# A change to a kernel

A Trainium2 kernel in Tile for eight cores. Each change is traced through the code before it is run; then its result is given, and at the end why.

## The inputs

From the reference program:

~~~python
kernel_name = 'mk_seq_preln_d1_jaxref_r8_c805de'
~~~

The reference program's inputs, by name, type and shape, before any split over the cores:

~~~text
L0_attn_x: bfloat16 [8, 512, 128]
L0_attn_ln0_g: bfloat16 [128]
L0_attn_ln0_b: bfloat16 [128]
L0_attn_ln1_g: bfloat16 [128]
L0_attn_ln1_b: bfloat16 [128]
L0_attn_time_decay: bfloat16 [128]
L0_attn_time_first: bfloat16 [128]
L0_attn_tm_k: bfloat16 [128]
L0_attn_tm_v: bfloat16 [128]
L0_attn_tm_r: bfloat16 [128]
L0_attn_Wk: bfloat16 [128, 128]
L0_attn_Wv: bfloat16 [128, 128]
L0_attn_Wr: bfloat16 [128, 128]
L0_attn_Wo: bfloat16 [128, 128]
L0_attn_cm_k: bfloat16 [128]
L0_attn_cm_r: bfloat16 [128]
L0_attn_Wck: bfloat16 [128, 512]
L0_attn_Wcv: bfloat16 [512, 128]
L0_attn_Wcr: bfloat16 [128, 128]
L0_ffn_ln1_g: bfloat16 [128]
L0_ffn_ln1_b: bfloat16 [128]
L0_ffn_ln2_g: bfloat16 [128]
L0_ffn_ln2_b: bfloat16 [128]
L0_ffn_Wq: bfloat16 [128, 128]
L0_ffn_Wk: bfloat16 [128, 128]
L0_ffn_Wv: bfloat16 [128, 128]
L0_ffn_Wo: bfloat16 [128, 128]
L0_ffn_Wg: bfloat16 [128, 8]
L0_ffn_W1: bfloat16 [8, 128, 512]
L0_ffn_b1: bfloat16 [8, 512]
L0_ffn_W2: bfloat16 [8, 512, 128]
L0_ffn_b2: bfloat16 [8, 128]
~~~

## The kernel

This version passes the check below. Lines that stand in the diff are not repeated here, as marked.

~~~python
import concourse.bass as bass
import concourse.tile as tile
from concourse import mybir
from concourse.masks import make_identity
from concourse.libnrt import PhysicalAddress, get_dma_mask_from_physical, logical_to_physical_core_id
F32 = mybir.dt.float32
BF = mybir.dt.bfloat16
HF = mybir.dt.float16
ACT = mybir.ActivationFunctionType
ALU = mybir.AluOpType
T, C, FF, E, H = 512, 128, 512, 8, 16
EPS = 1e-5
SHIFT = 40.0
def input_shard_spec():
    return {"L0_attn_x": (("core_a", "core_b", "hbm"), None, None)}
def kernel(tc, ins, outs):
    nc = tc.nc
    V, S, G, P = nc.vector, nc.scalar, nc.gpsimd, nc.tensor
    A = lambda n: ins["L0_attn_" + n]
    Fn = lambda n: ins["L0_ffn_" + n]
    out = outs[0]
    with tc.sbuf_pool(name="w", bufs=1) as wp, tc.sbuf_pool(name="a", bufs=1) as ap:
        def wt(shape, dt=BF, name=None):
            return wp.tile(shape, dt, name=name)
        def at(shape, dt=BF, name=None):
            return ap.tile(shape, dt, name=name)
        S.preload_act_table_set("natural_log_exp_and_others")
        xtok = at([128, 4, 128], BF, "xtok")
        names = [("a", "ln0_g"), ("a", "ln0_b"), ("a", "tm_k"), ("a", "tm_v"), ("a", "tm_r"),
                 ("a", "time_decay"), ("a", "time_first")]
        names2 = [("a", "ln1_g"), ("a", "ln1_b"), ("a", "cm_k"), ("a", "cm_r"),
                  ("f", "ln1_g"), ("f", "ln1_b"), ("f", "ln2_g"), ("f", "ln2_b")]
        NV, NV2 = len(names), len(names2)
        vrow = wt([NV, 128], BF, "vrow")
        vrow2 = wt([NV2, 128], BF, "vrow2")
        src = {sn: (A(sn[1]) if sn[0] == "a" else Fn(sn[1])) for sn in names + names2}
        nc.sync.dma_start(out=xtok[:].rearrange("p (f k) c -> p f k c", f=2), in_=A("x")[0].rearrange("(f p k) c -> p f k c", f=2, k=2))
        for i in range(NV):
            (nc.sync if i % 2 else nc.scalar).dma_start(out=vrow[i:i + 1, :], in_=src[names[i]][:].unsqueeze(0))
        ident = wt([128, 128], BF, "ident")
        make_identity(nc, ident[:])
        def load(name, src, shape, eng):
            t = wt(shape, BF, name)
            eng.dma_start(out=t[:], in_=src)
            return t
        wk = load("wk", A("Wk")[:], [128, 128], nc.scalar)
        wv = load("wv", A("Wv")[:], [128, 128], nc.sync)
        wr = load("wr", A("Wr")[:], [128, 128], nc.sync)
        wo = load("wo", A("Wo")[:], [128, 128], G)
        for i in range(NV2):
            (nc.sync if i % 2 else G).dma_start(out=vrow2[i:i + 1, :], in_=src[names2[i]][:].unsqueeze(0))
        wck = load("wck", A("Wck")[:], [128, 512], nc.sync)
        wcr = load("wcr", A("Wcr")[:], [128, 128], G)
        wcv = load("wcv", A("Wcv")[:].rearrange("(c p) d -> p c d", p=128), [128, 4, 128], nc.sync)
        fq = load("fq", Fn("Wq")[:], [128, 128], nc.sync)
        fk = load("fk", Fn("Wk")[:], [128, 128], nc.sync)
        fv = load("fv", Fn("Wv")[:], [128, 128], nc.sync)
        fo = load("fo", Fn("Wo")[:], [128, 128], nc.sync)
        fg = load("fg", Fn("Wg")[:], [128, 8], nc.sync)
        b2 = load("b2", Fn("b2")[:], [8, 128], nc.sync)
        b1r = load("b1r", Fn("b1")[:].rearrange("e (c p) -> (e c) p", p=128), [32, 128], nc.sync)
        w1 = load("w1", Fn("W1")[:].rearrange("e d f -> d e f"), [128, 8, 512], nc.sync)
        w2 = load("w2", Fn("W2")[:].rearrange("e (c p) d -> p e c d", p=128), [128, 8, 4, 128], nc.sync)
        identh = wt([128, 128], HF, "identh")
        cm = wt([128, 128], BF, "cm")
        jm = wt([128, 128], BF, "jm")
        G.memset(jm[:], 1.0 / 128)
        eps1 = wt([128, 1], F32, "eps1")
        G.memset(eps1[:], EPS)
        eps2 = wt([128, 1], F32, "eps2")
        G.memset(eps2[:], EPS * EPS)
# ... lines 72 to 78 stand in the diff
        b1t = wt([128, 32], F32, "b1t")
        ctxT = at([128, 512], HF, "ctxT")
        xmT = at([128, 512], HF, "xmT")
        xl2 = at([128, 512], HF, "xl2")
        qT = at([128, 512], HF, "qT")
# ... lines 84 to 92 stand in the diff
                V.bn_stats(out=st0[:, n, :], in_=xtok[:, n, :])
            for n in range(4):
                V.bn_aggr(out=mv0[:, n, :], in_=st0[:, n, :])
            lr0 = at([128, 2, 4], F32, "lr0")
            r0 = at([128, 2, 4], F32, "r0")
            S.activation(out=lr0[:, 0, :], in_=mv0[:, :, 1], func=ACT.Ln, bias=eps2[:], scale=1.0 + EPS)
            S.activation(out=lr0[:, 1, :], in_=mv0[:, :, 1], func=ACT.Ln, bias=eps1[:], scale=1.0)
            S.activation(out=r0[:], in_=lr0[:], func=ACT.Exp, scale=-0.5)
            V.tensor_copy(out=identh[:], in_=ident[:])
            pv = ps((128, 8), BF)
            P.transpose(pv[:, :NV], vrow[:], ident[:NV, :NV])
# ... lines 104 to 113 stand in the diff
                    n = 2 * f + k
                    V.tensor_scalar(out=xbt[:, n, :], in0=xtok[:, n, :], scalar1=mv0[:, n, 0:1],
                                    scalar2=r0[:, 0, n:n + 1], op0=ALU.subtract, op1=ALU.mult)
# ... lines 117 to 134 stand in the diff
                P.matmul(pt, lhsT=wa, rhs=hv(x, f, 2), start=True, stop=False)
                P.matmul(pt, lhsT=wb, rhs=hv(x, f, 1), start=False, stop=True)
            pp = at([128, 512], F32, "pp")
            ar = at([128, 4, 512], HF, "ar")
            gg = at([128, 512], F32, "gg")
            G.memset(ar[:, 0, 0:1], 0.0)
            G.memset(gg[:, 0:1], 0.0)
            ku = at([128, 512], F32, "ku")
            e1 = at([128, 512], F32, "e1")
            e2 = at([128, 512], HF, "e2")
            ff = at([128, 2, 512], HF, "ff")
            vb = at([128, 512], HF, "vb")
            sr = at([128, 512], F32, "sr")
            srh = at([128, 512], HF, "srh")
            ab = at([128, 2, 514], HF, "ab")
            G.memset(ab[:, :, 0:2], 0.0)
            ev = at([128, 512], HF, "ev")
            fv2 = at([128, 512], HF, "fv2")
            den = at([128, 512], HF, "den")
            ld = at([128, 512], F32, "ld")
            rd = at([128, 512], HF, "rd")
            num = at([128, 512], HF, "num")
            rwkv = at([128, 512], HF, "rwkv")
# ... lines 158 to 206 stand in the diff
            wom = wt([128, 1], F32, "wom")
            V.tensor_reduce(out=wom[:], in_=wo[:], axis=mybir.AxisListType.X, op=ALU.add)
# ... lines 209 to 219 stand in the diff
            xh = at([128, 512], HF, "xh")
            xcm = at([128, 514], HF, "xcm")
            G.memset(xcm[:, 0:2], 0.0)
            s2 = at([128, 512], F32, "s2")
            sg = at([128, 512], HF, "sg")
            kk = at([128, 4, 512], HF, "kk")
            rk = at([128, 512], F32, "rk")
            hT = at([128, 512], HF, "hT")
            G.memset(vaug[:], 1.0)
            def var_of(xc, f):
                S.activation(out=hv(sq, f), in_=xc, func=ACT.Square)
                var = ps((128, 256))
                P.matmul(var[:], lhsT=jm[:], rhs=hv(sq, f), start=True, stop=True)
                return var
# ... lines 234 to 291 stand in the diff
        G.memset(ones[:], 1.0)
        def tk(t, f, k):
            return t[:, 256 * f:256 * f + 256].rearrange("c (p k) -> c k p", k=2)[:, k, :]
        rz = at([128, 4, 16], F32, "rz")
        ctok = at([128, 4, 128], HF, "ctok")
        st2 = at([128, 4, 6], F32, "st2")
        mv2 = at([128, 4, 2], F32, "mv2")
        r2 = at([128, 4, 1], F32, "r2")
        ve = at([128, 4, 1], F32, "ve")
        mh = wt([128, 4, 1], F32, "mh")
        G.memset(mh[:], -0.5)
        xh2 = at([128, 4, 128], HF, "xh2")
        mT = at([128, 512], HF, "mT")
        top = at([128, 4, 8], F32, "top")
        ts = at([128, 4], F32, "ts")
        lgs = at([128, 4, 8], F32, "lgs")
        dl = at([128, 4, 8], F32, "dl")
        mk = at([128, 4, 8], F32, "mk")
        gate = at([128, 4, 8], F32, "gate")
        gateb = at([128, 4, 8], HF, "gateb")
        gT = at([8, 4, 128], HF, "gT")
        acc = at([128, 4, 128], F32, "acc")
        yo = at([128, 512], BF, "yo")
        ok = at([128, 2, 32], F32, "ok")
# ... lines 316 to 326 stand in the diff
            for f in range(2):
# ... lines 328 to 335 stand in the diff
                        kt = 2 * kp_ + i
                        P.matmul(sp[:, gi, 256 * i:256 * i + 256],
                                 lhsT=km[32 * g:32 * g + 32, j, kt * 128:(kt + 1) * 128],
                                 rhs=qT[32 * g:32 * g + 32, 256 * f:256 * f + 256], start=True, stop=True,
# ... lines 340 to 345 stand in the diff
                        ev_ = et[:, gi, 256 * i:256 * i + 256].rearrange("p (q k) -> p k q", k=2)
                        kt = 2 * kp_ + i
# ... lines 348 to 364 stand in the diff
                    P.matmul(x2[:, k, :], lhsT=ctxT[:, 256 * f + 128 * k:256 * f + 128 * k + 128], rhs=fo[:],
                             start=False, stop=True)
                    V.bn_stats(out=st2[:, 2 * f + k, :], in_=x2[:, k, :])
                for k in range(2):
# ... lines 369 to 382 stand in the diff
                    P.matmul(lg[:, k, :], lhsT=mT[:, n * 128:n * 128 + 128], rhs=fg[:], start=True, stop=True)
                V.tensor_copy(out=lgs[:, ns, :], in_=lg[:])
                for k in range(2):
                    V.max(out=top[:, 2 * f + k, :], in_=lgs[:, 2 * f + k, :])
                V.tensor_tensor(out=ts[:, ns], in0=top[:, ns, 0], in1=top[:, ns, 1], op=ALU.add)
                V.scalar_tensor_tensor(out=dl[:, ns, :], in0=lgs[:, ns, :], scalar=-2.0,
# ... lines 389 to 397 stand in the diff
                else:
                    V.tensor_scalar(out=dl[:, ns, :], in0=dl[:, ns, :], scalar1=30.0, scalar2=None, op0=ALU.min)
                    S.activation(out=dl[:, ns, :], in_=dl[:, ns, :], func=ACT.Exp)
                    V.tensor_scalar(out=dl[:, ns, :], in0=dl[:, ns, :], scalar1=1.0, scalar2=None, op0=ALU.add)
# ... lines 402 to 411 stand in the diff
                    P.matmul(pr[:, k, :], lhsT=ctxT[:, 256 * f + 128 * k:256 * f + 128 * k + 128], rhs=fo[:],
                             start=False, stop=False)
# ... lines 414 to 461 stand in the diff
                ov = out[:].rearrange("r (f p k) c -> f p r (k c)", f=2, k=2)[f]
                for arm in tc.SwitchCoreId([mybir.EngineType.Pool, mybir.EngineType.SP]):
                    rank = arm.logical % 8
                    base = arm.logical - rank
                    phys = [logical_to_physical_core_id(base + r, arm.node_id_4) for r in range(8)]
                    if rank:
                        pa = PhysicalAddress.from_phys(phys[0], node_id=arm.node_id_4)
                        cc.remote_dma(every[:, rank, fs], yo[:, fs], remote_sem=cc.sems[f], pid=pa.pnc,
                                      routing_id=pa.rid,
                                      dma_engine_mask=get_dma_mask_from_physical(phys[rank], phys[0]))
                    else:
                        if f == 0:
                            cc.wait_entry_barrier(synchronizes=[every[:]])
                        n = sum(bin(get_dma_mask_from_physical(p, phys[0])).count("1") for p in phys[1:])
                        cc.wait_inc(cc.sems[f], n, acquire=[every[:, :, fs]])
                        nc.sync.dma_start(out=ov[:, 0, :], in_=yo[:, fs])
                        nc.sync.dma_start(out=ov[:, 1:8, :], in_=every[:, 1:8, fs])
~~~

## The check

Each version is built for the chip and then run in the instruction-level simulator with its race detector on. The run must end, and the outputs must be finite and agree with the reference within bounds. A version can fail by a data race, a semaphore race, a deadlock, NaN or inf, wrong values, a read of memory that it has not written, or a refusal by the build. The simulator fills memory that was never written with NaN and refuses most reads of bytes that still belong to an earlier tile. Tile gives a tile its slot at its first write; tiles of one tag take their slots in the order in which the code first writes them, while other ready work may be reordered; a deadlock over slots is found when the kernel is built. The race detector takes semaphore waits and drains, with what follows from them, as order. Queue order serves between TensorE's matmuls and transposes, except in the row-tile case below; on another engine it does not order a compute instruction's write after an earlier compute instruction's read, whatever the distance. It also counts as data races, when nothing orders them, two engines on one PSUM bank and 32-partition quadrant, reads included; two matmuls from different row tiles of one tiling mode into one bank and quadrant; and two Pool instructions in which different Q7 cores both read or both write the same 16 partitions, the cores being counted from each operand's start partition. A wait on an engine's compute instruction covers its earlier compute instructions. Most reads of SBUF or PSUM bytes last written under another tensor's name are refused, padding included.

## Change 1, to the kernel above

~~~diff
--- before.py
+++ after.py
@@ -72,7 +72,6 @@
         c30 = wt([128, 1], F32, "c30")
         G.memset(c30[:], 30.0)
         every = at([128, 8, 512], BF, "every")
-        G.memset(every[:], 0.0)
         vec = wt([128, 8], F32, "vec")
         vec2 = wt([128, 8], F32, "vec2")
         hm = wt([128, 4], F32, "hm")
@@ -84,9 +83,12 @@
         kf = at([128, 512], HF, "kf")
         km = at([128, 4, 512], HF, "km")
         vaug = at([128, 4, 16, 9], HF, "vaug")
+        ET = mybir.EngineType
         with tc.psum_pool(name="pm", bufs=8) as pm:
             def ps(shape=(128, 512), dt=F32):
                 return pm.tile(list(shape), dt, name="ps")
+            man = tc.manual_schedule(engines={ET.Activation, ET.DVE, ET.Pool, ET.PE})
+            man.__enter__()
             st0 = at([128, 4, 6], F32, "st0")
             mv0 = at([128, 4, 2], F32, "mv0")
             for n in range(4):
@@ -104,10 +106,24 @@
             V.tensor_copy(out=vec[:, :NV], in_=pv[:, :NV])
             col = {sn: vec[:, i:i + 1] for i, sn in enumerate(names)}
             col.update({sn: vec2[:, i:i + 1] for i, sn in enumerate(names2)})
+            dw = wt([128, 1], F32, "dw")
+            S.activation(out=dw[:], in_=col[("a", "time_decay")], func=ACT.Exp)
+            V.tensor_scalar(out=dw[:], in0=dw[:], scalar1=-1.0, scalar2=None, op0=ALU.mult)
+            def mixw(w, t, n, tag, eng, eng2=None):
+                wa = wt([128, n], HF, "wa" + tag)
+                wb = wt([128, n], HF, "wb" + tag)
+                if eng is S:
+                    S.activation(out=wa[:], in_=w[:], func=ACT.Copy, scale=t)
+                else:
+                    eng.tensor_scalar(out=wa[:], in0=w[:], scalar1=t, scalar2=None, op0=ALU.mult)
+                (eng2 or eng).tensor_tensor(out=wb[:], in0=w[:], in1=wa[:], op=ALU.subtract)
+                return wa, wb
+            wka, wkb = mixw(wk, col[("a", "tm_k")], 128, "k", V)
+            wra, wrb = mixw(wr, col[("a", "tm_r")], 128, "r", S, G)
+            wva, wvb = mixw(wv, col[("a", "tm_v")], 128, "v", S, G)
             xbt = at([128, 4, 128], HF, "xbt")
             xlt = at([128, 4, 128], HF, "xlt")
             xa = at([128, 514], HF, "xa")
-            G.memset(xa[:, 0:2], 0.0)
             for f in range(2):
                 px = ps((128, 2, 128), HF)
                 for k in range(2):
@@ -117,18 +133,6 @@
                     P.transpose(px[:, k, :], xbt[:, n, :], identh[:])
                 V.tensor_scalar(out=xa[:, 2 + 256 * f:258 + 256 * f].rearrange("c (p k) -> c k p", k=2), in0=px[:],
                                 scalar1=col[("a", "ln0_g")], scalar2=col[("a", "ln0_b")], op0=ALU.mult, op1=ALU.add)
-            def mixw(w, t, n, tag, eng):
-                wa = wt([128, n], HF, "wa" + tag)
-                wb = wt([128, n], HF, "wb" + tag)
-                eng.tensor_scalar(out=wa[:], in0=w[:], scalar1=t, scalar2=None, op0=ALU.mult)
-                eng.tensor_tensor(out=wb[:], in0=w[:], in1=wa[:], op=ALU.subtract)
-                return wa, wb
-            dw = wt([128, 1], F32, "dw")
-            S.activation(out=dw[:], in_=col[("a", "time_decay")], func=ACT.Exp)
-            V.tensor_scalar(out=dw[:], in0=dw[:], scalar1=-1.0, scalar2=None, op0=ALU.mult)
-            wka, wkb = mixw(wk, col[("a", "tm_k")], 128, "k", V)
-            wva, wvb = mixw(wv, col[("a", "tm_v")], 128, "v", G)
-            wra, wrb = mixw(wr, col[("a", "tm_r")], 128, "r", G)
             def hv(t, f, o=0):
                 return t[:, o + 256 * f:o + 256 * f + 256]
             def mix2(wa, wb, x, f, pt):
@@ -158,49 +162,96 @@
             kp, vp, rp = [None] * 2, [None] * 2, [None] * 2
             HH = range(2)
             for f in HH:
-                kp[f] = ps((128, 256))
-                mix2(wka[:], wkb[:], xa, f, kp[f][:])
+                for lst, a_, b_ in ((kp, wka, wkb), (rp, wra, wrb), (vp, wva, wvb)):
+                    lst[f] = ps((128, 256))
+                    mix2(a_[:], b_[:], xa, f, lst[f][:])
+            FS = [slice(0, 256), slice(256, 512)]
+            LO, HI = (1, 256), (256, 512)
+            def d_scan(f):
                 V.tensor_tensor_scan(out=hv(pp, f), data0=dw[:].broadcast_to([128, 256]), data1=kp[f][:],
                                      initial=-1e38 if f == 0 else pp[:, 255:256], op0=ALU.add, op1=ALU.max)
-                lo = 1 if f == 0 else 256
-                hi = 256 * f + 256
-                S.activation(out=hv(ku, f), in_=kp[f][:], func=ACT.Identity, bias=col[("a", "time_first")])
+            def d_ar(f):
+                lo, hi = LO[f], HI[f]
                 V.scalar_tensor_tensor(out=ar[:, 0, lo:hi], in0=pp[:, lo - 1:hi - 1], scalar=dw[:], in1=pp[:, lo:hi],
                                        op0=ALU.add, op1=ALU.subtract)
-                S.activation(out=hv(e1, f), in_=hv(ar[:, 0, :], f), func=ACT.Exp)
                 V.tensor_tensor(out=hv(ar[:, 1, :], f), in0=kp[f][:], in1=hv(pp, f), op=ALU.subtract)
-                S.activation(out=hv(e2, f), in_=hv(ar[:, 1, :], f), func=ACT.Exp)
+            def a_ku(f):
+                S.activation(out=hv(ku, f), in_=kp[f][:], func=ACT.Identity, bias=col[("a", "time_first")])
+            def p_gg(f):
+                lo, hi = LO[f], HI[f]
                 G.tensor_tensor(out=gg[:, lo:hi], in0=ku[:, lo:hi], in1=pp[:, lo - 1:hi - 1], op=ALU.subtract)
-                vp[f] = ps((128, 256))
-                mix2(wva[:], wvb[:], xa, f, vp[f][:])
-                S.activation(out=hv(vb, f), in_=vp[f][:], func=ACT.Copy)
-                V.tensor_tensor_scan(out=hv(ab[:, 1, :], f, 2), data0=hv(e1, f), data1=hv(e2, f),
-                                     initial=0.0 if f == 0 else ab[:, 1, 257:258], op0=ALU.mult, op1=ALU.add)
-                V.tensor_tensor(out=hv(ev, f), in0=hv(e2, f), in1=hv(vb, f), op=ALU.mult)
-                V.tensor_tensor_scan(out=hv(ab[:, 0, :], f, 2), data0=hv(e1, f), data1=hv(ev, f),
-                                     initial=0.0 if f == 0 else ab[:, 0, 257:258], op0=ALU.mult, op1=ALU.add)
-                V.tensor_scalar(out=hv(ar[:, 2, :], f), in0=hv(gg, f), scalar1=-1.0, scalar2=0.0, op0=ALU.mult, op1=ALU.min)
-                V.tensor_scalar(out=hv(ar[:, 3, :], f), in0=hv(gg, f), scalar1=0.0, scalar2=None, op0=ALU.min)
-                fsl = slice(256 * f, hi)
-                S.activation(out=ff[:, :, fsl], in_=ar[:, 2:4, fsl], func=ACT.Exp)
-                G.tensor_tensor(out=hv(fv2, f), in0=ff[:, 1, fsl], in1=hv(vb, f), op=ALU.mult)
-                V.tensor_tensor(out=hv(den, f), in0=ff[:, 0, fsl], in1=hv(ab[:, 1, :], f, 1), op=ALU.mult)
-                V.tensor_tensor(out=hv(den, f), in0=hv(den, f), in1=ff[:, 1, fsl], op=ALU.add)
-                S.activation(out=hv(ld, f), in_=hv(den, f), func=ACT.Ln)
-                S.activation(out=hv(rd, f), in_=hv(ld, f), func=ACT.Exp, scale=-1.0)
-                rp[f] = ps((128, 256))
-                mix2(wra[:], wrb[:], xa, f, rp[f][:])
+            def a_sig(f):
                 S.activation(out=hv(sr, f), in_=rp[f][:], func=ACT.Relu, bias=c30[:])
                 S.activation(out=hv(sr, f), in_=hv(sr, f), func=ACT.Exp, scale=-1.0, bias=c30[:])
                 S.activation(out=hv(sr, f), in_=hv(sr, f), func=ACT.Ln, bias=1.0)
                 S.activation(out=hv(srh, f), in_=hv(sr, f), func=ACT.Exp, scale=-1.0)
-                V.tensor_tensor(out=hv(num, f), in0=ff[:, 0, fsl], in1=hv(ab[:, 0, :], f, 1), op=ALU.mult)
+            def a_e(f):
+                S.activation(out=hv(e1, f), in_=hv(ar[:, 0, :], f), func=ACT.Exp)
+                S.activation(out=hv(e2, f), in_=hv(ar[:, 1, :], f), func=ACT.Exp)
+            def a_vb(f):
+                S.activation(out=hv(vb, f), in_=vp[f][:], func=ACT.Copy)
+            def d_bb(f):
+                V.tensor_tensor_scan(out=hv(ab[:, 1, :], f, 2), data0=hv(e1, f), data1=hv(e2, f),
+                                     initial=0.0 if f == 0 else ab[:, 1, 257:258], op0=ALU.mult, op1=ALU.add)
+            def d_aa(f):
+                V.tensor_tensor(out=hv(ev, f), in0=hv(e2, f), in1=hv(vb, f), op=ALU.mult)
+                V.tensor_tensor_scan(out=hv(ab[:, 0, :], f, 2), data0=hv(e1, f), data1=hv(ev, f),
+                                     initial=0.0 if f == 0 else ab[:, 0, 257:258], op0=ALU.mult, op1=ALU.add)
+            def d_g(f):
+                V.tensor_scalar(out=hv(ar[:, 2, :], f), in0=hv(gg, f), scalar1=-1.0, scalar2=0.0, op0=ALU.mult, op1=ALU.min)
+                V.tensor_scalar(out=hv(ar[:, 3, :], f), in0=hv(gg, f), scalar1=0.0, scalar2=None, op0=ALU.min)
+            def a_ff(f):
+                S.activation(out=ff[:, :, FS[f]], in_=ar[:, 2:4, FS[f]], func=ACT.Exp)
+            def p_fv(f):
+                G.tensor_tensor(out=hv(fv2, f), in0=ff[:, 1, FS[f]], in1=hv(vb, f), op=ALU.mult)
+            def d_den(f):
+                V.tensor_tensor(out=hv(den, f), in0=ff[:, 0, FS[f]], in1=hv(ab[:, 1, :], f, 1), op=ALU.mult)
+                V.tensor_tensor(out=hv(den, f), in0=hv(den, f), in1=ff[:, 1, FS[f]], op=ALU.add)
+            def a_rd(f):
+                S.activation(out=hv(ld, f), in_=hv(den, f), func=ACT.Ln)
+                S.activation(out=hv(rd, f), in_=hv(ld, f), func=ACT.Exp, scale=-1.0)
+            def d_num(f):
+                V.tensor_tensor(out=hv(num, f), in0=ff[:, 0, FS[f]], in1=hv(ab[:, 0, :], f, 1), op=ALU.mult)
                 V.tensor_tensor(out=hv(num, f), in0=hv(num, f), in1=hv(fv2, f), op=ALU.add)
                 V.tensor_tensor(out=hv(num, f), in0=hv(num, f), in1=hv(srh, f), op=ALU.mult)
+            def d_out(f):
                 V.tensor_tensor(out=hv(rwkv, f), in0=hv(num, f), in1=hv(rd, f), op=ALU.mult)
-            for n in range(4):
+            def p_xlt(n):
                 G.tensor_scalar(out=xlt[:, n, :], in0=xtok[:, n, :], scalar1=mv0[:, n, 0:1],
                                 scalar2=r0[:, 1, n:n + 1], op0=ALU.subtract, op1=ALU.mult)
+            a_ku(0)
+            d_scan(0)
+            a_sig(0)
+            d_ar(0)
+            a_e(0)
+            p_gg(0)
+            d_scan(1)
+            a_vb(0)
+            a_ku(1)
+            d_bb(0)
+            d_ar(1)
+            a_e(1)
+            p_gg(1)
+            d_aa(0)
+            d_g(0)
+            a_ff(0)
+            a_vb(1)
+            p_xlt(0)
+            p_fv(0)
+            d_bb(1)
+            d_den(0)
+            a_rd(0)
+            d_aa(1)
+            d_g(1)
+            a_ff(1)
+            d_num(0)
+            p_fv(1)
+            p_xlt(1)
+            a_sig(1)
+            d_out(0)
+            d_den(1)
+            a_rd(1)
+            d_num(1)
             pv2 = ps((128, 8), BF)
             P.transpose(pv2[:], vrow2[:], ident[:NV2, :NV2])
             V.tensor_copy(out=vec2[:], in_=pv2[:])
@@ -209,11 +260,15 @@
             V.tensor_scalar(out=wom[:], in0=wom[:], scalar1=-1.0 / 128, scalar2=None, op0=ALU.mult)
             woc = wt([128, 128], HF, "woc")
             V.tensor_scalar(out=woc[:], in0=wo[:], scalar1=wom[:], scalar2=None, op0=ALU.add)
-            wcra, wcrb = mixw(wcr, col[("a", "cm_r")], 128, "cr", G)
-            wcka, wckb = mixw(wck, col[("a", "cm_k")], 512, "ck", G)
+            d_out(1)
+            p_xlt(2)
+            p_xlt(3)
+            wcra, wcrb = mixw(wcr, col[("a", "cm_r")], 128, "cr", V)
+            wcka, wckb = mixw(wck, col[("a", "cm_k")], 512, "ck", V)
             V.tensor_reduce(out=hm[:], in_=ident[:].rearrange("p (g j d) -> p j g d", g=4, j=4),
                             axis=mybir.AxisListType.XY, op=ALU.add)
             V.tensor_tensor(out=cm[:], in0=ident[:], in1=jm[:], op=ALU.subtract)
+            man.__exit__(None, None, None)
             sq = at([128, 512], BF, "sq")
             lv = at([128, 512], F32, "lv")
             rs = at([128, 2, 512], F32, "rs")
@@ -234,58 +289,70 @@
             def rstd(var, f, i, scale, epst):
                 S.activation(out=hv(lv, f), in_=var[:], func=ACT.Ln, bias=epst[:], scale=scale)
                 S.activation(out=hv(rs[:, i, :], f), in_=hv(lv, f), func=ACT.Exp, scale=-0.5)
+            tv = lambda t, k: t[:].rearrange("c (p k) -> c k p", k=2)[:, k, :]
+            x1c, xx1, var1, kv, xc2, var2 = ([None] * 2 for _ in range(6))
             for f in HH:
-                tv = lambda t, k: t[:].rearrange("c (p k) -> c k p", k=2)[:, k, :]
-                x1c = ps((128, 256))
-                P.matmul(x1c[:], lhsT=woc[:], rhs=hv(rwkv, f), start=True, stop=False)
-                xx1 = ps((128, 256))
-                for k in range(2):
-                    P.matmul(tv(x1c, k), lhsT=xlt[:, 2 * f + k, :], rhs=identh[:], start=False, stop=(k == 1))
-                P.matmul(xx1[:], lhsT=wo[:], rhs=hv(rwkv, f), start=True, stop=False)
-                for k in range(2):
-                    P.matmul(tv(xx1, k), lhsT=xlt[:, 2 * f + k, :], rhs=identh[:], start=False, stop=False)
-                    P.matmul(tv(xx1, k), lhsT=xtok[:, 2 * f + k, :], rhs=ident[:], start=False, stop=(k == 1))
-                var1 = var_of(x1c[:], f)
-                rstd(var1, f, 0, 1.0, eps1)
-                V.tensor_tensor(out=hv(xh, f), in0=x1c[:], in1=hv(rs[:, 0, :], f), op=ALU.mult)
+                x1c[f] = ps((128, 256))
+                P.matmul(x1c[f][:], lhsT=woc[:], rhs=hv(rwkv, f), start=True, stop=False)
+                for k in range(2):
+                    P.matmul(tv(x1c[f], k), lhsT=xlt[:, 2 * f + k, :], rhs=identh[:], start=False, stop=(k == 1))
+                var1[f] = var_of(x1c[f][:], f)
+                rstd(var1[f], f, 0, 1.0, eps1)
+                V.tensor_tensor(out=hv(xh, f), in0=x1c[f][:], in1=hv(rs[:, 0, :], f), op=ALU.mult)
                 V.tensor_scalar(out=hv(xcm, f, 2), in0=hv(xh, f), scalar1=col[("a", "ln1_g")],
                                 scalar2=col[("a", "ln1_b")], op0=ALU.mult, op1=ALU.add)
-                kv = ps((128, 256))
-                for c in range(4):
+            for f in HH:
+                kv[f] = ps((128, 256))
+            for c in range(4):
+                for f in HH:
                     kc = ps((128, 256))
                     mix2(wcka[:, c * 128:(c + 1) * 128], wckb[:, c * 128:(c + 1) * 128], xcm, f, kc[:])
-                    S.activation(out=hv(kk[:, c, :], f), in_=kc[:], func=ACT.Relu)
-                    V.tensor_tensor(out=hv(kk[:, c, :], f), in0=hv(kk[:, c, :], f), in1=hv(kk[:, c, :], f), op=ALU.mult)
-                    P.matmul(kv[:], lhsT=wcv[:, c, :], rhs=hv(kk[:, c, :], f), start=(c == 0), stop=(c == 3))
-                rrp = ps((128, 256))
-                mix2(wcra[:], wcrb[:], xcm, f, rrp[:])
-                S.activation(out=hv(s2, f), in_=rrp[:], func=ACT.Relu, bias=c30[:])
-                S.activation(out=hv(s2, f), in_=hv(s2, f), func=ACT.Exp, scale=-1.0, bias=c30[:])
-                S.activation(out=hv(s2, f), in_=hv(s2, f), func=ACT.Ln, bias=1.0)
-                S.activation(out=hv(sg, f), in_=hv(s2, f), func=ACT.Exp, scale=-1.0)
-                V.tensor_tensor(out=hv(rk, f), in0=kv[:], in1=hv(sg, f), op=ALU.mult)
-                V.tensor_tensor(out=hv(xmT, f), in0=hv(rk, f), in1=xx1[:], op=ALU.add)
-                xc2 = ps((128, 256))
-                P.matmul(xc2[:], lhsT=cm[:], rhs=hv(xmT, f), start=True, stop=True)
-                var2 = var_of(xc2[:], f)
-                rstd(var2, f, 0, 1.0 + EPS, eps2)
-                V.tensor_tensor(out=hv(xh, f), in0=xc2[:], in1=hv(rs[:, 0, :], f), op=ALU.mult)
+                    kkv = hv(kk[:, c, :], f)
+                    S.activation(out=kkv, in_=kc[:], func=ACT.Relu)
+                    V.tensor_tensor(out=kkv, in0=kkv, in1=kkv, op=ALU.mult)
+                    P.matmul(kv[f][:], lhsT=wcv[:, c, :], rhs=kkv, start=(c == 0), stop=(c == 3))
+                if c < 2:
+                    f = c
+                    rrp = ps((128, 256))
+                    mix2(wcra[:], wcrb[:], xcm, f, rrp[:])
+                    S.activation(out=hv(s2, f), in_=rrp[:], func=ACT.Relu, bias=c30[:])
+                    S.activation(out=hv(s2, f), in_=hv(s2, f), func=ACT.Exp, scale=-1.0, bias=c30[:])
+                    S.activation(out=hv(s2, f), in_=hv(s2, f), func=ACT.Ln, bias=1.0)
+                    S.activation(out=hv(sg, f), in_=hv(s2, f), func=ACT.Exp, scale=-1.0)
+            for f in HH:
+                xx1[f] = ps((128, 256))
+                P.matmul(xx1[f][:], lhsT=wo[:], rhs=hv(rwkv, f), start=True, stop=False)
+                for k in range(2):
+                    P.matmul(tv(xx1[f], k), lhsT=xlt[:, 2 * f + k, :], rhs=identh[:], start=False, stop=False)
+                    P.matmul(tv(xx1[f], k), lhsT=xtok[:, 2 * f + k, :], rhs=ident[:], start=False, stop=(k == 1))
+                V.tensor_tensor(out=hv(rk, f), in0=kv[f][:], in1=hv(sg, f), op=ALU.mult)
+                V.tensor_tensor(out=hv(xmT, f), in0=hv(rk, f), in1=xx1[f][:], op=ALU.add)
+                xc2[f] = ps((128, 256))
+                P.matmul(xc2[f][:], lhsT=cm[:], rhs=hv(xmT, f), start=True, stop=True)
+                var2[f] = var_of(xc2[f][:], f)
+                rstd(var2[f], f, 0, 1.0 + EPS, eps2)
+                V.tensor_tensor(out=hv(xh, f), in0=xc2[f][:], in1=hv(rs[:, 0, :], f), op=ALU.mult)
                 V.tensor_scalar(out=hv(hT, f), in0=hv(xh, f), scalar1=col[("f", "ln1_g")],
                                 scalar2=col[("f", "ln1_b")], op0=ALU.mult, op1=ALU.add)
-                kp2, qp, vp2 = ps((128, 256)), ps((128, 256)), ps((128, 2, 128))
+                rstd(var2[f], f, 1, 1.0, eps1)
+                V.tensor_tensor(out=hv(xl2, f), in0=xc2[f][:], in1=hv(rs[:, 1, :], f), op=ALU.mult)
+            for f in HH:
+                kp2, qp = ps((128, 256)), ps((128, 256))
                 P.matmul(kp2[:], lhsT=fk[:], rhs=hv(hT, f), start=True, stop=True)
                 P.matmul(qp[:], lhsT=fq[:], rhs=hv(hT, f), start=True, stop=True)
                 S.activation(out=hv(kf, f), in_=kp2[:], func=ACT.Copy)
-                V.tensor_copy(out=hv(qT, f), in_=qp[:])
+                if f == 0:
+                    S.activation(out=hv(qT, f), in_=qp[:], func=ACT.Copy)
+                else:
+                    V.tensor_copy(out=hv(qT, f), in_=qp[:])
                 for j in range(4):
                     V.tensor_scalar(out=hv(km[:, j, :], f), in0=hv(kf, f), scalar1=hm[:, j:j + 1], scalar2=None,
                                     op0=ALU.mult)
+                vp2 = ps((128, 2, 128))
                 for k in range(2):
                     n = 2 * f + k
                     P.matmul(vp2[:, k, :], lhsT=hT[:, n * 128:(n + 1) * 128], rhs=fv[:], start=True, stop=True)
                 V.tensor_copy(out=vaug[:, 2 * f:2 * f + 2, :, 0:8], in_=vp2[:].rearrange("p n (h d) -> p n h d", d=8))
-                rstd(var2, f, 1, 1.0, eps1)
-                V.tensor_tensor(out=hv(xl2, f), in0=xc2[:], in1=hv(rs[:, 1, :], f), op=ALU.mult)
         zz = wt([1, 512], BF, "zz")
         G.memset(zz[:], 0.0)
         ones = wt([128, 1], BF, "ones")
@@ -316,11 +383,8 @@
         okc = at([128, 2], F32, "okc")
         okb = at([128, 2], BF, "okb")
         flag = at([1, 1], mybir.dt.int32, "flag")
-        with tc.psum_pool(name="psc", bufs=2) as psc, tc.psum_pool(name="pcx", bufs=2) as pcx, \
-                tc.psum_pool(name="pps", bufs=2) as pps, tc.sbuf_pool(name="et", bufs=4) as ep, \
-                tc.sbuf_pool(name="hh", bufs=8) as hp:
-            def sc2():
-                return psc.tile([128, 2, 512], F32, name="sc")
+        with tc.psum_pool(name="pcx", bufs=2) as pcx, tc.psum_pool(name="pps", bufs=2) as pps, \
+                tc.sbuf_pool(name="et", bufs=4) as ep, tc.sbuf_pool(name="hh", bufs=12) as hp:
             def ph(shape, dt=F32):
                 return pps.tile(list(shape), dt, name="ph")
             ctx = []
@@ -328,8 +392,8 @@
                 c = pcx.tile([128, 512], F32, name="ctx")
                 P.matmul(c[:, 0:288], lhsT=zz[:, 0:128], rhs=zz[:, 0:288], start=True, stop=False, skip_group_check=True)
                 ctx.append(c[:, 0:288].rearrange("p (a h d) -> p a h d", a=2, h=16))
-            def att(f, j, gp, kp_):
-                sp = sc2()
+            def att_s(psc, f, j, gp, kp_):
+                sp = psc.tile([128, 2, 512], F32, name="sc")
                 for gi in range(2):
                     g = 2 * gp + gi
                     for i in range(2):
@@ -340,6 +404,8 @@
                                  tile_position=(32 * g, 0))
                 et = ep.tile([128, 2, 512], BF, name="et")
                 S.activation(out=et[:], in_=sp[:], func=ACT.Exp, scale=8.0 ** -0.5, bias=-SHIFT)
+                return et
+            def att_v(et, f, j, gp, kp_):
                 for gi in range(2):
                     h = 4 * (2 * gp + gi) + j
                     for i in range(2):
@@ -348,17 +414,19 @@
                         for k in range(2):
                             P.matmul(ctx[f][:, k, h, :], lhsT=ev_[:, k, :], rhs=vaug[:, kt, h, :],
                                      start=False, stop=(kt == 3), skip_group_check=True)
-            def post_a(f, cx):
+            def post(f, cx, tanh):
                 ns = slice(2 * f, 2 * f + 2)
                 V.reciprocal(out=rz[:, ns, :], in_=cx[:, :, :, 8])
                 V.tensor_tensor(out=ctok[:, ns, :].rearrange("p a (h d) -> p (a h) d", d=8),
                                 in0=cx[:, :, :, 0:8].rearrange("p a h d -> p (a h) d"),
                                 in1=rz[:, ns, :].rearrange("p a h -> p (a h)").unsqueeze(2).broadcast_to([128, 32, 8]),
                                 op=ALU.mult)
+                yield
                 pct = ph((128, 256), HF)
                 for k in range(2):
                     P.transpose(pct[:, k * 128:(k + 1) * 128], ctok[:, 2 * f + k, :], identh[:])
                 V.tensor_copy(out=ctxT[:, 256 * f:256 * f + 256], in_=pct[:])
+                yield
                 x2 = ph((128, 2, 128))
                 for k in range(2):
                     P.matmul(x2[:, k, :], lhsT=tk(xl2, f, k), rhs=identh[:], start=True, stop=False)
@@ -369,14 +437,18 @@
                     V.bn_aggr(out=mv2[:, 2 * f + k, :], in_=st2[:, 2 * f + k, :])
                 V.tensor_scalar(out=ve[:, ns, :], in0=mv2[:, ns, 1:2], scalar1=EPS, scalar2=None, op0=ALU.add)
                 G.tensor_tensor(out=r2[:, ns, :], in0=ve[:, ns, :], in1=mh[:, ns, :], op=ALU.pow)
-                pm2 = ph((128, 2, 128), HF)
                 for k in range(2):
                     n = 2 * f + k
                     V.tensor_scalar(out=xh2[:, n, :], in0=x2[:, k, :], scalar1=mv2[:, n, 0:1], scalar2=r2[:, n, :],
                                     op0=ALU.subtract, op1=ALU.mult)
+                yield
+                pm2 = ph((128, 2, 128), HF)
+                for k in range(2):
+                    n = 2 * f + k
                     P.transpose(pm2[:, k, :], xh2[:, n, :], identh[:])
                 V.tensor_scalar(out=mT[:, 256 * f:256 * f + 256], in0=pm2[:].rearrange("c k p -> c (k p)"),
                                 scalar1=col[("f", "ln2_g")], scalar2=col[("f", "ln2_b")], op0=ALU.mult, op1=ALU.add)
+                yield
                 lg = ph((128, 2, 8))
                 for k in range(2):
                     n = 2 * f + k
@@ -389,9 +461,7 @@
                                        in1=ts[:, ns].unsqueeze(2).broadcast_to([128, 2, 8]), op0=ALU.mult, op1=ALU.add)
                 V.tensor_tensor(out=mk[:, ns, :], in0=lgs[:, ns, :],
                                 in1=top[:, ns, 1].unsqueeze(2).broadcast_to([128, 2, 8]), op=ALU.is_ge)
-                return x2
-            def post_b(f, x2, tanh):
-                ns = slice(2 * f, 2 * f + 2)
+                yield
                 if tanh:
                     S.activation(out=dl[:, ns, :], in_=dl[:, ns, :], func=ACT.Tanh, scale=-0.5)
                     V.tensor_scalar(out=dl[:, ns, :], in0=dl[:, ns, :], scalar1=0.5, scalar2=0.5, op0=ALU.mult, op1=ALU.add)
@@ -402,10 +472,12 @@
                     V.reciprocal(out=dl[:, ns, :], in_=dl[:, ns, :])
                 V.tensor_tensor(out=gate[:, ns, :], in0=dl[:, ns, :], in1=mk[:, ns, :], op=ALU.mult)
                 V.tensor_copy(out=gateb[:, ns, :], in_=gate[:, ns, :])
+                yield
                 pg = ph((8, 2, 128), HF)
                 for k in range(2):
                     P.transpose(pg[:, k, :], gateb[:, 2 * f + k, :], identh[:])
                 V.tensor_copy(out=gT[:, ns, :], in_=pg[:])
+                yield
                 pr = ph((128, 2, 128))
                 for k in range(2):
                     P.matmul(pr[:, k, :], lhsT=tk(xl2, f, k), rhs=identh[:], start=True, stop=False)
@@ -414,48 +486,91 @@
                     P.matmul(pr[:, k, :], lhsT=tk(xmT, f, k), rhs=identh[:], start=False, stop=False)
                     P.matmul(pr[:, k, :], lhsT=gT[:, 2 * f + k, :], rhs=b2[:], start=False, stop=True)
                 V.tensor_copy(out=acc[:, ns, :], in_=pr[:])
-            def expert(e, fs, last):
-                w = 256 * len(fs)
-                lo = 256 * fs[0]
-                hts = []
-                for c in range(4):
-                    if c % 2 == 0:
-                        h1 = sc2()
-                    P.matmul(h1[:, c % 2, 0:w], lhsT=w1[:, e, c * 128:(c + 1) * 128], rhs=mT[:, lo:lo + w], start=True, stop=True)
+            pb = ph((128, 32), BF)
+            P.transpose(pb[:], b1r[:], ident[:32, :32])
+            V.tensor_copy(out=b1t[:], in_=pb[:])
+            steps = [(f, j, gp, kq) for f in range(2) for j in range(4) for gp in range(2) for kq in range(2)]
+            manual = {ET.Activation, ET.PE, ET.DVE}
+            with tc.psum_pool(name="psc", bufs=2) as psc, tc.manual_schedule(engines=manual):
+                ets = {}
+                p0 = None
+                for i, st_ in enumerate(steps):
+                    ets[i] = att_s(psc, *st_)
+                    if i >= 2:
+                        att_v(ets.pop(i - 2), *steps[i - 2])
+                    if i == 17:
+                        p0 = post(0, ctx[0], False)
+                    if i in (17, 18, 19, 21, 22, 23, 25, 27):
+                        next(p0, None)
+                    if i == 28:
+                        for _ in p0:
+                            pass
+                for i in (30, 31):
+                    att_v(ets.pop(i), *steps[i])
+            with tc.psum_pool(name="ph1", bufs=4) as ph1:
+                def w1_chunk(e, c, lo, w, hts):
+                    h1 = ph1.tile([128, 512], F32, name="h1")
+                    P.matmul(h1[:, 0:w], lhsT=w1[:, e, c * 128:(c + 1) * 128], rhs=mT[:, lo:lo + w], start=True, stop=True)
                     ht = hp.tile([128, 512], BF, name="ht")
-                    S.activation(out=ht[:, 0:w], in_=h1[:, c % 2, 0:w], func=ACT.Gelu_apprx_tanh,
+                    S.activation(out=ht[:, 0:w], in_=h1[:, 0:w], func=ACT.Gelu_apprx_tanh,
                                  bias=b1t[:, e * 4 + c:e * 4 + c + 1])
                     hts.append(ht)
-                yp = pcx.tile([128, 512], F32, name="ctx")[:].rearrange("p (n c) -> p n c", n=4)
-                for n in range(2 * len(fs)):
+                def w2_tile(e, n, m, yp, hts, dst):
                     for c in range(4):
                         P.matmul(yp[:, n, :], lhsT=hts[c][:, n * 128:n * 128 + 128], rhs=w2[:, e, c, :],
                                  start=(c == 0), stop=(c == 3))
-                for n in range(2 * len(fs)):
-                    m = 2 * fs[0] + n
-                    V.scalar_tensor_tensor(out=(yo[:, m * 128:(m + 1) * 128] if m // 2 in last else acc[:, m, :]),
-                                           in0=yp[:, n, :], scalar=gate[:, m, e:e + 1],
+                    V.scalar_tensor_tensor(out=dst, in0=yp[:, n, :], scalar=gate[:, m, e:e + 1],
                                            in1=acc[:, m, :], op0=ALU.mult, op1=ALU.add)
-            pb = ph((128, 32), BF)
-            P.transpose(pb[:], b1r[:], ident[:32, :32])
-            V.tensor_copy(out=b1t[:], in_=pb[:])
-            steps = [(j, gp, kq) for j in range(4) for gp in range(2) for kq in range(2)]
-            with tc.manual_schedule(engines={mybir.EngineType.Activation}):
-                for st_ in steps:
-                    att(0, *st_)
-                x20 = post_a(0, ctx[0])
-                for i, st_ in enumerate(steps):
-                    if i == 9:
-                        post_b(0, x20, False)
-                    att(1, *st_)
-                x21 = post_a(1, ctx[1])
-                expert(0, [0], [])
-                expert(1, [0], [])
-                post_b(1, x21, True)
-                for e in range(2, 8):
-                    expert(e, [0, 1], [0] if e == 7 else [])
-                expert(0, [1], [])
-                expert(1, [1], [1])
+                def w2_jobs(e, fs, hts, last):
+                    box = []
+                    jobs = []
+                    for n in range(2 * len(fs)):
+                        def job(n=n):
+                            if not box:
+                                box.append(pcx.tile([128, 512], F32, name="ctx")[:].rearrange("p (n c) -> p n c", n=4))
+                            m = 2 * fs[0] + n
+                            dst = yo[:, m * 128:(m + 1) * 128] if m // 2 in last else acc[:, m, :]
+                            w2_tile(e, n, m, box[0], hts, dst)
+                        jobs.append(job)
+                    return jobs
+                def run(seq, jobs):
+                    for e, fs, last in seq:
+                        hts = []
+                        for c in range(4):
+                            w1_chunk(e, c, 256 * fs[0], 256 * len(fs), hts)
+                            if jobs:
+                                jobs.pop(0)()
+                        while jobs:
+                            jobs.pop(0)()
+                        jobs = w2_jobs(e, fs, hts, last)
+                    return jobs
+                with tc.manual_schedule(engines=manual):
+                    p1 = post(1, ctx[1], True)
+                    h0, h1_ = [], []
+                    for c in range(4):
+                        w1_chunk(0, c, 0, 256, h0)
+                    next(p1)
+                    next(p1)
+                    next(p1)
+                    w1_chunk(1, 0, 0, 256, h1_)
+                    w1_chunk(1, 1, 0, 256, h1_)
+                    next(p1)
+                    w1_chunk(1, 2, 0, 256, h1_)
+                    w1_chunk(1, 3, 0, 256, h1_)
+                    j0 = w2_jobs(0, [0], h0, [])
+                    j1 = w2_jobs(1, [0], h1_, [])
+                    next(p1)
+                    for jb in j0:
+                        jb()
+                    next(p1)
+                    for _ in p1:
+                        pass
+                    jobs = run([(e, [0, 1], [0] if e == 7 else []) for e in range(2, 8)], j1)
+                    for jb in jobs:
+                        jb()
+                    jobs = run([(0, [1], []), (1, [1], [1])], [])
+                    for jb in jobs:
+                        jb()
         with tc.collective(replica_groups=[list(range(8))], shared_outs=[every[:]], sems=2) as cc:
             for f in range(2):
                 fs = slice(256 * f, 256 * f + 256)
~~~

### Trace

1. Hunks, in diff order.
   - Removes `G.memset(every[:], 0.0)`; `every` is [128, 8, 512] BF.
   - Opens a manual schedule over Activation, DVE, Pool and PE in pool `pm`, tag `ps`, 8 banks.
   - Moves `dw` and `mixw` above the transposes; `wra` and `wva` now go through `S.activation(Copy, scale=t)`. Removes `G.memset(xa[:, 0:2], 0.0)`.
   - Drops the old mixes.
   - Splits the WKV part into small functions and allocates six tiles `kp`, `rp`, `vp` up front.
   - Moves `mixw` for `wcr` and `wck` to V and closes the schedule.
   - Regroups x1c, kv, kc, rrp, xx1 and xc2 over both halves.
   - Splits attention into `att_s` and `att_v`, turns `post` into a generator, scopes `psc`, adds `ph1` (4 banks), and raises `hh` to 12.

2. `every`: is it read unwritten? Core 0 reads `yo[:, fs]` for row 0 and `every[:, 1:8, fs]` for the rest. The seven peers write rows 1 to 7 by `cc.remote_dma(every[:, rank, fs], ...)`, and core 0 waits with `cc.wait_inc(cc.sems[f], n, acquire=[every[:, :, fs]])`. Row 0 is not read. The entry barrier for f = 0 names `every[:]`. The bytes read are all delivered by the peers, so the memset supplied no value that is used.

3. `ps` slots in the manual section: pv, px(0), px(1), kp0, rp0, vp0, kp1, rp1 make eight. The ninth, vp1, can take pv, which `V.tensor_copy(out=vec[:, :NV], in_=pv[:, :NV])` released earlier in the code. The tenth, pv2, can take px(0), released by the write of `xa`. No order asks PE to wait for a reader written after it, so there is no cycle.

4. New operands of `mixw`: `scale=t` is a column of `vec`, [128, 1] F32 in SBUF. The Trainium skill (ScalarE: Activation LUTs) says scale may be a per-partition pointer operand. `w` is BF in SBUF and the output is HF in SBUF. `G.tensor_tensor` reads SBUF only. `vec` is written by V before these lines. Legal and written.

5. `xa`: who writes columns 0 and 1 now? The allocation is `xa = at([128, 514], HF, "xa")`. The writer is `V.tensor_scalar(out=xa[:, 2 + 256 * f:258 + 256 * f]...)`. For f = 0 that is columns 2 to 257; for f = 1 it is 258 to 513. Columns 0 and 1 get nothing from it.

6. Who reads them? `mix2` issues `P.matmul(pt, lhsT=wa, rhs=hv(x, f, 2), start=True, stop=False)` and then `P.matmul(pt, lhsT=wb, rhs=hv(x, f, 1), start=False, stop=True)`, with `hv(t, f, o)` = `t[:, o + 256 * f:o + 256 * f + 256]`.
   - f = 0, o = 2: columns 2 to 257, all written.
   - f = 0, o = 1: columns 1 to 256; column 1 is not written.
   - f = 1, o = 1: columns 257 to 512, all written.
   
   Column 1 is the zero state in front of the first token.

7. Does another line close it? The surviving memsets cover `ar[:, 0, 0:1]`, `gg[:, 0:1]`, `ab[:, :, 0:2]`, `xcm[:, 0:2]`, `vaug`, `zz`, `ones` and constants. None names `xa`. The printed hunks cover the formerly omitted ranges 104 to 109, 117 to 134 and 158 to 206 in full, and no added line writes `xa`. The first reader is `mix2(a_[:], b_[:], xa, f, lst[f][:])` with f = 0 and lst = kp. The pools `w` and `a` have bufs=1 with distinct names, so column 1 is memory never written, filled with NaN. The sum over K reads column 1 for column 0 of kp[0], rp[0] and vp[0]. This follows on every schedule.

8. WKV order: `d_scan(1)` reads `pp[:, 255:256]` after `d_scan(0)`; `a_e(0)` follows `d_ar(0)`; `d_bb(0)` follows `a_e(0)`; `p_gg(0)` follows `a_ku(0)` and `d_scan(0)`; `d_num(1)` follows `p_fv(1)` and `a_sig(1)`; `d_out(1)` follows `a_rd(1)`. Every producer precedes its consumer in the code, so the manual order has no cycle.

9. `kv[0]` and `kv[1]` stay open across c = 0..3. Each `ps` tile is a bank of its own, so the start of a kc group does not clear the bits of kv. The x1c tiles are read by `var_of` and `xh` and then released, leaving room in eight banks.

10. Attention banks: pcx 2 + pps 2 + psc 2×2 = 8; later ph1 4 + 4 = 8. `et` has 4 slots: at step i, tiles i, i-1 and i-2 are alive, three. The loop runs `att_v` for 0 to 29, and the tail for 30 and 31. At i = 17 `att_v` of step 15, the last of f = 0, precedes `post(0, ...)`. Eight `next` calls at 17, 18, 19, 21, 22, 23, 25 and 27 meet seven yields and the end, and `None` absorbs the stop.

11. Experts: `ht` has 12 slots. h0, h1_ and e = 2 fill them; the e = 3 chunks take the slots of h0, whose `j0` jobs come earlier. The yp tile of `j0` takes ctx[0]'s slot, read in p0; that of `j1` takes ctx[1]'s, read in the first step of p1. `gate` and `acc` for half 0 come from p0. This closes.

12. Weighing: slots, banks, generators and `every` hold. One fault is certain: column 1 of `xa` is read by the first `wkb` matmul with no writer. It is met early, ahead of any output, as a read of unwritten memory. NaN in the output would be the same fault seen later, so the forecast is the unwritten read.

Verdict before the run: it reads memory that it has not written, or goes out of bounds (chance of passing: 3 in 100).

### Result

The version read memory that it had not written, or went out of bounds.

~~~text
concourse.bass_interp.WorkerFailure: Worker process crashed during simulation: 1 (exit code 1), 2 (exit code 1), 3 (exit code 1), 4 (exit code 1), 5 (exit code 1), 6 (exit code 1), 7 (exit code 1), 8 (exit code 1)
Worker 1 raised RuntimeError: Attempt to read data for sbuf tensor xa_220 (id: 57) accessed memory that's partially uninitialized
(The other workers' errors are in this exception's `raised`, and on stderr.)
~~~

## Trying a fix

Steps 5 to 7 found this fault: worker 1's `xa_220` (id: 57) is the tile `xa`, partially uninitialized because the change removed `G.memset(xa[:, 0:2], 0.0)`. The repair must supply zeros before `mix2` reads column 1; the allocation is the one place that serves all three mixes.

~~~diff
--- before.py
+++ after.py
@@ -125,4 +125,5 @@
             xlt = at([128, 4, 128], HF, "xlt")
             xa = at([128, 514], HF, "xa")
+            G.memset(xa[:, 0:2], 0.0)
             for f in range(2):
                 px = ps((128, 2, 128), HF)
~~~

The memset fills columns 0 and 1 while the two `tensor_scalar` writes fill 2 to 513, so every column `mix2` reads has a writer. In the manual Pool order it follows the subtractions for `wrb` and `wvb`, which depend on no read of `xa`, so no cycle arises. It takes no new space. The remaining risk is a second fault hidden behind the crash, in the regrouped schedule or in `every` without its memset; the build itself had already succeeded. Chance of passing: 85 in 100.

The patched version passed the check.

The run confirms that zeros in columns 0 and 1 of `xa` cure the fault; the patched version was not run on a chip. It gives up one deleted line of the change and keeps the manual schedule. "the one place that serves all three mixes" is too strong: the memset could also stand later, between the allocation and the first `mix2` call. The hunks passed together, so none is proven alone.

## Why change 1 failed

The rule that decides the case comes from the check's text: a version fails by a read of memory that it has not written. Before the change the deleted memset protected these lines, by supplying the zero previous token that the shift needs. Column 0 is not read by the printed mixes.

By the code a chip would be harmed too (not run there): whatever bytes stand in column 1 would enter the key, receptance and value of the first token, and the scans would carry those in the key and the value on.

The trace in hindsight. The forecast before the first run was right, and steps 5 to 7 decided it. Recounts agree: `pv`, two `px` and `kp[0]`, `rp[0]`, `vp[0]`, `kp[1]`, `rp[1]` make eight slots; `post` has seven yields against eight `next` calls; `att_v` runs for 0 to 29 and then 30 and 31. Step 7 rested on no hidden line, because the diff covers the ranges it needed. The pass of the patched version, which adds only the memset, settles for the simulator the doubts about `every`, the manual order, the PSUM slots and the expert tiles. The trace named no second fault, and the run showed none.

To carry over. When a change drops a memset, list the columns each remaining writer fills and compare them with every read of that tile, a shifted read at the first trip above all, where the shift reaches in front of the written range.
